# A change to a kernel

A Trainium2 kernel in raw Bass. Each change is traced through the code before it is run; then its result is given, and at the end why.

## The inputs

From the reference program:

~~~python
kernel_name = 'mk_seq_postln_d2_jaxref_r8_af3cf1'
~~~

The reference program's inputs, by name, type and shape:

~~~text
L0_attn_hidden_states: float32 [2, 1024, 128]
L0_attn_in_proj_w: float32 [512, 128]
L0_attn_conv_w: float32 [256, 4]
L0_attn_conv_b: float32 [256]
L0_attn_out_proj_w: float32 [128, 256]
L0_attn_log_dt: float32 [256]
L0_attn_A_re: float32 [256, 16]
L0_attn_A_im: float32 [256, 16]
L0_attn_C_re: float32 [256, 16]
L0_attn_C_im: float32 [256, 16]
L0_attn_D_skip: float32 [256]
L0_ffn_router_w: float32 [128, 64]
L0_ffn_router_b: float32 [64]
L0_ffn_w1: float32 [64, 128, 32]
L0_ffn_b1: float32 [64, 32]
L0_ffn_w2: float32 [64, 32, 128]
L0_ffn_b2: float32 [64, 128]
L0_ffn_sw1: float32 [2, 128, 256]
L0_ffn_sb1: float32 [2, 256]
L0_ffn_sw2: float32 [2, 256, 128]
L0_ffn_sb2: float32 [2, 128]
L1_attn_norm1_w: float32 [128]
L1_attn_norm2_w: float32 [128]
L1_attn_g_wq: float32 [128, 128]
L1_attn_g_kv_down: float32 [128, 32]
L1_attn_g_k_up: float32 [32, 32]
L1_attn_g_v_up: float32 [32, 32]
L1_attn_g_wo: float32 [128, 128]
L1_attn_l_wq: float32 [128, 128]
L1_attn_l_wk: float32 [128, 32]
L1_attn_l_wv: float32 [128, 32]
L1_attn_l_wo: float32 [128, 128]
L1_ffn_Wr: float32 [128, 8]
L1_ffn_br: float32 [8]
L1_ffn_W1: float32 [8, 128, 512]
L1_ffn_W2: float32 [8, 512, 128]
~~~

## The kernel

This version passes the check below. Parts that the changes do not touch are left out, as marked.

~~~python
import numpy as np
from contextlib import ExitStack
import concourse.bass as bass
from concourse import mybir
B, L, DM = 2, 1024, 128
T = B * L
CH = 512
NCH = T // CH
DIN, NST = 256, 16
MH = DIN // 128
Q = 32
NJ = L // Q
GC = 8
NG = MH * 32 // GC
E1, H1, ES, HS1 = 64, 32, 2, 256
KB1 = E1 * H1 // 128
KBS = ES * HS1 // 128
E2, FF2 = 8, 512
H, KVH, HD, LAT, WIN = 16, 4, 8, 32, 32
QL = 128 - WIN
NL = -(-L // QL)
LP = WIN + NL * QL
NQT = L // 128
NT = T // 128
EPS_LN, EPS_RMS = 1e-5, 1e-6
MAGIC = 12582912.0
TWO_PI = 6.283185
C1, C2 = 6.28125, 0.0019350051879882812
C3 = 2 * np.pi - C1 - C2
LOG2E, LN2H, LN2L = 1.4426950408889634, 0.693359375, -2.12194440e-4
K_Q31, K_MRE, K_MIM, K_LROW, K_JROW, K_SEL = 0, 1, 2, 3, 36, 68
K_MEAN, K_HEAD, K_DEN, K_ID, K_CAUS, K_BAND, K_N = 72, 200, 328, 456, 584, 712, 808
def constants():
# ... lines 34 to 64 left out
    first = np.tile(np.arange(E2, 0, -1, dtype=np.float32), (128, NT))
# ... lines 66 to 70 left out
def lay_out(x):
# ... lines 72 to 113 left out
    a["r2_b"] = np.tile(x["L1_ffn_br"], (128, 1))
# ... lines 115 to 118 left out
def spread(ap, axis, n):
    dims = [list(d) for d in ap.ap]
    return bass.AP(tensor=ap.tensor, offset=ap.offset, ap=dims[:axis] + [[0, n]] + dims[axis:])
def build(nc, dram, out, stages=99):
    f32, bf16, i32 = mybir.dt.float32, mybir.dt.bfloat16, mybir.dt.int32
    ALU, ACT, AX = mybir.AluOpType, mybir.ActivationFunctionType, mybir.AxisListType
    ADD, SUB, MUL = ALU.add, ALU.subtract, ALU.mult
    stack = ExitStack()
    def sem(name):
        return stack.enter_context(nc.semaphore(name))
    def sb(name, shape, dt=f32):
        return stack.enter_context(nc.sbuf_tensor(name, shape, dt))
    with stack:
        cst = sb("cst", [128, K_N])
        X = sb("X", [128, T])
        xn = sb("xn", [128, B, LP])
        work = sb("work", [128, 4 * T + 256])
        dev, sq, y0 = (work[:, n * T:(n + 1) * T] for n in range(3))
        arena = sb("arena", [128, 33000])
        wts = {name: sb("w_" + name, list(dram[name].shape)) for name in dram
               if name.split("_")[0] in ("r1", "m1", "norm", "g", "l", "r2", "sel2", "first")
               and name != "m1_w2"}
        two = [stack.enter_context(nc.psum_tensor(f"banks{i}", [128, 2, CH], f32)) for i in range(4)]
        two_banks = [two[0], two[1]]
        bank = [two[i // 2][:, i % 2, :] for i in range(8)]
        def place(at, *shape, dt=f32):
            n = int(np.prod(shape))
            words = n // (2 if dt == bf16 else 1)
            assert at + words <= 33000, (at, shape)
            v = arena[:, at:at + words]
            if dt != f32:
                v = v.bitcast(dt)
            names = "abcd"[:len(shape)]
            return v.rearrange(f"p ({' '.join(names)}) -> p {' '.join(names)}",
                               **{k: s for k, s in zip(names, shape)})
        def const(at, n, rows=128):
            return cst[0:rows, at:at + n]
        chain = {}
        def link(eng, ins):
            s = chain[eng.engine]
            s[1] += 1
            ins.then_inc(s[0], 1)
            eng.wait_ge(s[0], s[1])
# ... lines 162 to 171 left out
        normed = sem("normed")
        def tok(c):
            return slice(c * CH, (c + 1) * CH)
        def xn_tok(c):
            return xn[:, c // 2, WIN + c % 2 * CH:WIN + (c % 2 + 1) * CH]
        def pe_norm(pe, k, rms):
            if not rms:
                for c in range(NCH):
                    pe.wait_ge(resid_ready, NCH * resid_index[k] + c + 1)
                    pe.matmul(bank[c][:, :], const(K_MEAN, 128), X[:, tok(c)], start=True, stop=True)\
                        .then_inc(mean_ready, 1)
            for c in range(NCH):
                pe.wait_ge(square_ready, NCH * k + c + 1)
                pe.matmul(bank[4 + c][:, :], const(K_MEAN, 128), sq[:, tok(c)], start=True, stop=True)\
                    .then_inc(var_ready, 1)
        def act_norm(act, k, rms):
# ... lines 188 to 194 left out
                    act.wait_ge(dev_ready, ln_index[k] * NCH + c + 1)
                act.activation(sq[:, tok(c)], X[:, tok(c)] if rms else dev[:, tok(c)], ACT.Square)\
                    .then_inc(square_ready, 1)
            for c in range(NCH):
                act.wait_ge(var_ready, NCH * k + c + 1)
                link(act, act.activation(y0[:, tok(c)], bank[4 + c][:, :], ACT.Ln,
                                         bias=eps[:, rms:rms + 1]))
                act.activation(y0[:, tok(c)], y0[:, tok(c)], ACT.Exp, scale=-0.5).then_inc(guess_ready, 1)
        def rsqrt_step(dve, guess, square, tmp, eps_value):
            link(dve, dve.scalar_tensor_tensor(tmp, guess, -0.5, guess, MUL, MUL))
            link(dve, dve.scalar_tensor_tensor(tmp, square, eps_value, tmp, ADD, MUL))
            link(dve, dve.scalar_tensor_tensor(guess, tmp, 1.5, guess, ADD, MUL))
# ... lines 207 to 222 left out
        eps = sb("eps", [128, 2])
# ... lines 224 to 230 left out
        at = MH * T
# ... lines 232 to 235 left out
        EU = place(at, 64, 32); at += 2048
        EV = place(at, 64, 32); at += 2048
        F1 = place(at, 64, Q + 1); at += 64 * (Q + 1)
        F2 = place(at, 64, Q + 1); at += 64 * (Q + 1)
        TP = place(at, 64, Q); at += 2048
# ... lines 241 to 255 left out
        kd = nc.dram_tensor("taps", (4, 64, 64), f32, kind="Internal").ap()
# ... lines 257 to 340 left out
        def lookup(act, n, dst, src, func, **kw):
            act.wait_ge(tables, n)
            act.activation(dst, src, func, **kw).then_inc(looked_up, 1)
# ... lines 344 to 376 left out
        def to_turns(dve, f, w, k):
            link(dve, dve.tensor_scalar(k, w, 1 / (2 * np.pi), MAGIC, MUL, ADD))
            link(dve, dve.tensor_scalar(k, k, MAGIC, None, SUB))
            for part in (C1, C2, C3):
                link(dve, dve.scalar_tensor_tensor(w, k, -part, w, MUL, ADD))
            return dve.tensor_scalar(f, w, 1 / (2 * np.pi), None, MUL)
        def wrap(dve, v, k):
            link(dve, dve.tensor_scalar(k, v, MAGIC, MAGIC, ADD, SUB))
            link(dve, dve.tensor_tensor(v, v, k, SUB))
# ... lines 386 to 426 left out
            def cmul(re, im, ar, ai, br, bi, conj):
                link(dve, dve.tensor_tensor(t1, ar, br, MUL))
                link(dve, dve.tensor_tensor(t2, ai, bi, MUL))
                link(dve, dve.tensor_tensor(re, t1, t2, ADD if conj else SUB))
                link(dve, dve.tensor_tensor(t1, ai, br, MUL))
                link(dve, dve.tensor_tensor(t2, ar, bi, MUL))
                link(dve, dve.tensor_tensor(im, t1, t2, SUB if conj else ADD))
# ... lines 434 to 479 left out
        def act_tables(act):
            a1, f1, v1 = (w[:, 0:1024].rearrange("p (c n) -> p c n", n=NST) for w in tmpw[:3])
            mag1, s1, h1 = (w[:, 1024:2048].rearrange("p (c n) -> p c n", n=NST) for w in tmpw[:3])
            lookup(act, 1, SN2, FR2, ACT.Sin, scale=TWO_PI)
            lookup(act, 1, SH2, FR2, ACT.Sin, scale=TWO_PI / 2)
            lookup(act, 3, s1, v1, ACT.Sin, scale=TWO_PI)
            lookup(act, 3, h1, v1, ACT.Sin, scale=TWO_PI / 2)
            lookup(act, 3, mag1, a1, ACT.Exp, scale=q31)
        def act_tables2(act):
            v2, m2, s2, h2 = (w.rearrange("p (c l) -> p c l", l=Q + 1) for w in tmpw)
            lookup(act, 6, m2, m2, ACT.Exp)
            lookup(act, 6, s2, v2, ACT.Sin, scale=TWO_PI)
            lookup(act, 6, h2, v2, ACT.Sin, scale=TWO_PI / 2)
            act.wait_ge(tables, 7)
            act.activation(cos_j, sin_j, ACT.Sin, scale=TWO_PI / 2).then_inc(looked_up, 1)
            act.wait_ge(looked_up, 9)
            act.activation(sin_j, sin_j, ACT.Sin, scale=TWO_PI).then_inc(looked_up, 1)
# ... lines 497 to 578 left out
        def sp_moe1(sp):
            names = [n for n in wts]
            for n in names:
                sp.dma_start(wts[n][:, :], dram[n]).then_inc(m1_in, 16)
            sp.wait_ge(y_ready, NG)
            sp.dma_start(m1_w2, dram["m1_w2"].rearrange("p (a b) -> p a b", b=128)).then_inc(late_in, 16)
            sp.dma_start(sel1_f, dram["sel1"].rearrange("p (a b) -> p a b", b=128)).then_inc(late_in, 16)
# ... lines 586 to 593 left out
            def turn(g):
                if g == 0:
                    pe.wait_ge(cw_ready, 1)
                if g >= 2:
                    pe.wait_ge(cwt_split, g - 1)
                for t in range(4 * g, 4 * g + 4):
                    ins = pe.transpose(bank[3 + g % 2][:, 128 * (t % 4):128 * (t % 4) + 128],
                                       cw2[:, t].rearrange("p a e -> p (a e)"), const(K_ID, 128))
                ins.then_inc(cwt_ready, 1)
# ... lines 603 to 708 left out
        q9 = [place(8448 * b, H, NL * QL, dt=bf16) for b in range(B)]
        k9 = [place(16896 + 2176 * b, KVH, LP, dt=bf16) for b in range(B)]
        vt = place(21248, B * NL, KVH, 32)
        rope = place(24064, 2, L + CH)
        parts = [place(27136 + 768 * n, 3, CH, dt=bf16) for n in range(3)]
        rot = [work[:, CH * n:CH * n + CH] for n in range(3)]
        rot2 = work[:, CH * 3:CH * 4]
        rsq = [work[:, CH * n:CH * n + CH] for n in (4, 5)]
        rgs = [work[:, CH * n:CH * n + CH] for n in (6, 7)]
        rtm = work[:, CH * 8:CH * 9]
        lat = work[0:LAT, CH * 12:CH * 16]
        probs = [work[:, 2 * CH * n:2 * CH * n + 2 * CH] for n in range(3)]
        osb = [work[:, CH * n:CH * n + CH] for n in (6, 7)]
        rec = work[:, CH * 8:CH * 9]
        onrm = [work[:, CH * n:CH * n + CH] for n in (9, 10)]
        q_dram = [nc.dram_tensor(f"q_parts{n}", (3, 128, T), bf16, kind="Internal").ap() for n in range(2)]
        k_dram = [nc.dram_tensor(f"k_parts{n}", (3, 32, T), bf16, kind="Internal").ap() for n in range(2)]
        lat_ready, lat_copied, v_ready, v_copied = (sem(n) for n in ("lat_ready", "lat_copied", "v_ready", "v_copied"))
        rope_in, pr_ready, rot_ready, rsq_ready, ms_ready, gs_ready, parts_ready = (
            sem(n) for n in ("rope_in", "pr_ready", "rot_ready", "rsq_ready", "ms_ready", "gs_ready", "parts_ready"))
        parts_out = [sem(f"parts_out{n}") for n in range(3)]
        in9 = [sem(f"relayout_in{b}") for b in range(B)]
        pads = sem("pads")
        x_in = place(30000, T)
        x_kept, x_added = sem("x_kept"), sem("x_added")
        def pool_attn(pool):
            for c in range(NCH):
                pool.wait_ge(normed, NCH + c + 1)
                pool.tensor_copy(x_in[:, tok(c)], X[:, tok(c)]).then_inc(x_kept, 1)
            for c in range(NCH):
                pool.wait_ge(x_kept, c + 1)
                pool.wait_ge(normed, NCH * 3 + c + 1)
                pool.tensor_tensor(X[:, tok(c)], X[:, tok(c)], x_in[:, tok(c)], ADD).then_inc(x_added, 1)
        scores_ready, exp_done, masked, pv_done = (sem(n) for n in ("scores_ready", "exp_done", "masked", "pv_done"))
        osb_ready, den_ready, on_ready, wo_ready, added = (
            sem(n) for n in ("osb_ready", "den_ready", "on_ready", "wo_ready", "added"))
        NIT = 1 + NCH
        sends = [KVH if i == 0 else 1 for i in range(NIT)] * 2
        slot_of = [j % 3 for j in range(2 * NIT)]
        def sent(j):
            return 16 * sum(sends[m] for m in range(j + 1) if slot_of[m] == slot_of[j])
        def item_banks(i):
            return [(4, 5), (2, 3), (0, 1), (2, 3), (0, 1)][i]
        def sp_attn(sp, n):
            if n == 0:
                sp.wait_ge(normed, 2 * NCH)
            else:
                sp.wait_ge(parts_ready, NIT)
            sp.dma_start(rope, dram["rope"][n]).then_inc(rope_in, 16)
            sp.wait_ge(pads, 1)
            for i in range(NIT):
                j = NIT * n + i
                sp.wait_ge(parts_ready, j + 1)
                p = parts[slot_of[j]]
                if i == 0:
# ... lines 764 to 766 left out
                else:
                    sp.dma_start(q_dram[n][:, :, tok(i - 1)].rearrange("a r t -> r a t"), p)\
                        .then_inc(parts_out[slot_of[j]], 16)
                if i in (2, 4):
                    b = i // 2 - 1
                    for m in range(NIT * n, j + 1):
                        sp.wait_ge(parts_out[slot_of[m]], sent(m))
                    if n == 1 and b == 0:
                        sp.wait_ge(pv_done, PG)
                    for a in range(3):
                        for c in range(3):
                            r = slice((3 * a + c) * HD, (3 * a + c) * HD + HD)
                            sp.dma_start(q9[b][r, :, 0:L], q_dram[n][c, :, L * b:L * b + L]
                                         .rearrange("(h d) t -> d h t", d=HD)).then_inc(in9[b], 16)
                            sp.dma_start(k9[b][r, :, WIN:WIN + L], k_dram[n][a, :, L * b:L * b + L]
                                         .rearrange("(h d) t -> d h t", d=HD)).then_inc(in9[b], 16)
        def v_tiles(n):
            return [(b, i) for b in range(B) for i in range(NL if n else NQT)]
        def pe_proj(pe, n):
# ... lines 786 to 800 left out
            def project(i):
                j = NIT * n + i
                b0, b1 = item_banks(i)
                if i == 2:
                    pe.wait_ge(v_copied, n + 1)
                if i >= 3:
                    pe.wait_ge(rot_ready, j - 1)
                if i == 0:
                    for w, bk in ((0, b0), (32, b1)):
                        for c in range(NCH):
                            x = lat[:, tok(c)] if n == 0 else xn_tok(c)
                            ins = pe.matmul(bank[bk][32 * c:32 * c + 32, :], kv[:, w:w + 32], x, start=True, stop=True)
                else:
                    for w, bk in ((0, b0), (128, b1)):
                        ins = pe.matmul(bank[bk][:, :], q[:, w:w + 128], xn_tok(i - 1), start=True, stop=True)
                ins.then_inc(pr_ready, 1)
            def mean_square(i):
                j = NIT * n + i
                pe.wait_ge(rsq_ready, j + 1)
                if i >= 2:
                    pe.wait_ge(parts_ready, j - 1)
                pe.matmul(bank[6 + i % 2][:, :], const(K_HEAD, 128), rsq[i % 2], start=True, stop=True)\
                    .then_inc(ms_ready, 1)
            project(0)
            project(1)
# ... lines 826 to 830 left out
        def act_proj(act, n):
            if n == 0:
                for c in range(NCH):
                    act.wait_ge(lat_ready, c + 1)
                    act.activation(lat[:, tok(c)], bank[c % 2][0:LAT, :], ACT.Copy).then_inc(lat_copied, 1)
            def squares(i):
                j = NIT * n + i
                act.wait_ge(rot_ready, j + 1)
                if i >= 2:
                    act.wait_ge(ms_ready, j - 1)
                act.activation(rsq[i % 2], rot[i % 3], ACT.Square).then_inc(rsq_ready, 1)
            squares(0)
            squares(1)
            for i in range(NIT):
                j = NIT * n + i
                act.wait_ge(ms_ready, j + 1)
                if i >= 2:
                    act.wait_ge(parts_ready, j - 1)
                link(act, act.activation(rgs[i % 2], bank[6 + i % 2][:, :], ACT.Ln, bias=eps[:, 1:2]))
                act.activation(rgs[i % 2], rgs[i % 2], ACT.Exp, scale=-0.5).then_inc(gs_ready, 1)
                if i + 2 < NIT:
                    squares(i + 2)
        def dve_proj(dve, n):
            if n == 0:
                for b in range(B):
                    dve.memset(k9[b][0:9 * HD, :, 0:WIN], 0.0)
                    dve.memset(k9[b][0:9 * HD, :, WIN + L:LP], 0.0)
                    ins = dve.memset(q9[b][0:9 * HD, :, L:NL * QL], 0.0)
                ins.then_inc(pads, 1)
            else:
                dve.wait_ge(pv_done, PG)
            link(dve, dve.memset(vt, 1.0))
            if n == 1:
                for b in range(B):
                    link(dve, dve.memset(vt[0:WIN, NL * b], 0.0))
            dve.wait_ge(v_ready, n + 1)
            nt = len(v_tiles(n))
            for t0 in range(0, nt, 16):
                m = min(16, nt - t0)
                ins = dve.tensor_copy(vt[:, t0:t0 + m, :, 0:HD], bank[t0 // 16][:, 0:32 * m]
                                      .rearrange("p (t k d) -> p t k d", k=KVH, d=HD))
            ins.then_inc(v_copied, 1)
            dve.wait_ge(rope_in, 16 * (n + 1))
            def rotate(i):
                j = NIT * n + i
                b0, b1 = item_banks(i)
                at = L if i == 0 else (i - 1) % 2 * CH
                dve.wait_ge(pr_ready, j + 1)
                if j >= 3:
                    dve.wait_ge(parts_ready, j - 2 if i >= 3 else NIT * n)
                r = rot[i % 3]
                link(dve, dve.tensor_tensor(r, bank[b0][:, :], rope[:, 0, at:at + CH], MUL))
                link(dve, dve.tensor_tensor(rot2, bank[b1][:, :], rope[:, 1, at:at + CH], MUL))
                dve.tensor_tensor(r, r, rot2, ADD).then_inc(rot_ready, 1)
            def finish(i):
                j = NIT * n + i
                r, p = rot[i % 3], parts[slot_of[j]]
                dve.wait_ge(gs_ready, j + 1)
                rsqrt_step(dve, rgs[i % 2], bank[6 + i % 2][:, :], rtm, EPS_RMS)
                link(dve, dve.tensor_tensor(r, r, rgs[i % 2], MUL))
                if j >= 3:
                    dve.wait_ge(parts_out[slot_of[j]], sent(j - 3))
                link(dve, dve.tensor_copy(p[:, 0], r))
                link(dve, dve.tensor_tensor(r, r, p[:, 0], SUB))
                link(dve, dve.tensor_copy(p[:, 1], r))
                dve.tensor_tensor(p[:, 2], r, p[:, 1], SUB).then_inc(parts_ready, 1)
            rotate(0)
            rotate(1)
            for i in range(NIT):
                if i + 2 < NIT:
                    rotate(i + 2)
                finish(i)
        def tiles(n):
            if n == 0:
                return [(b, t, t + 1) for b in range(B) for t in range(NQT)]
            return [(b, t, 1) for b in range(B) for t in range(NL)]
        def pairs(n):
            return [(o, kt, hp) for o, (b, t, nk) in enumerate(tiles(n)) for kt in range(nk) for hp in range(2)]
        PG, PL = len(pairs(0)), len(pairs(1))
        width = (128, QL)
        base_s, base_o = (0, PG), (0, len(tiles(0)))
        masks_before = (0, 2 * len(tiles(0)))
        def ends(n):
            last = {}
            for s, (o, _, _) in enumerate(pairs(n)):
                last[o] = s
            return {s: o for o, s in last.items()}
        D_COPY, D_DEN, D_OUTS = 2, 3, (9, 5)
        def wo_group(n, o):
            b, t, _ = tiles(n)[o]
            per = 4 if n == 0 else 5
            w = width[n]
            count = NQT if n == 0 else NL
            first = t // per * per
            full = t % per == per - 1 or t == count - 1
            g = sum(1 for m in range(o) if wo_full(n, m))
            return (t % per) * w, full, (L * b + first * w, min(L * b + (t + 1) * w, L * b + L)), g
        def wo_full(n, o):
            b, t, _ = tiles(n)[o]
            per = 4 if n == 0 else 5
            return t % per == per - 1 or t == (NQT if n == 0 else NL) - 1
        def pe_core(pe, n):
            P, E, TL, w = pairs(n), ends(n), tiles(n), width[n]
            wo = wts["g_o" if n == 0 else "l_o"]
            def scores(s):
                o, kt, hp = P[s]
                b, t, _ = TL[o]
                if hp == 0 and kt == 0 and t == 0:
                    pe.wait_ge(in9[b], 18 * 16 * (n + 1))
                if s == 0:
                    pe.wait_ge(parts_ready, NIT * (n + 1))
                if s >= 2:
                    pe.wait_ge(exp_done, base_s[n] + s - 1)
                for kv in (2 * hp, 2 * hp + 1):
                    k0 = WIN + 128 * kt if n == 0 else QL * t
                    out_ = bank[2 * (s % 2) + kv % 2][:, 0:4 * w].rearrange("p (h q) -> p h q", h=4)
                    ins = pe.matmul(out_, k9[b][0:9 * HD, kv, k0:k0 + 128],
                                    q9[b][0:9 * HD, 4 * kv:4 * kv + 4, w * t:w * t + w], start=True, stop=True)
                ins.then_inc(scores_ready, 1)
            def values(s):
                o, kt, hp = P[s]
                b, t, nk = TL[o]
                if kt == nk - 1:
                    pe.wait_ge(masked, masks_before[n] + 2 * o + hp + 1)
                else:
                    pe.wait_ge(exp_done, base_s[n] + s + 1)
                if kt == 0 and hp == 0 and o >= 2:
                    pe.wait_ge(osb_ready, base_o[n] + o - 1)
                tile = (NQT if n == 0 else NL) * b + (kt if n == 0 else t)
                for kv in (2 * hp, 2 * hp + 1):
                    ins = pe.matmul(bank[4 + o % 2][32 * kv:32 * kv + 32, 0:4 * w], vt[:, tile, kv, :],
                                    probs[s % 3][:, (kv % 2) * CH:(kv % 2) * CH + 4 * w],
                                    start=(kt == 0), stop=(kt == nk - 1))
                ins.then_inc(pv_done, 1)
            def denominators(o):
                pe.wait_ge(osb_ready, base_o[n] + o + 1)
                if o >= 1:
                    pe.wait_ge(on_ready, base_o[n] + o)
                pe.matmul(bank[6][:, 0:4 * w], const(K_DEN, 128), osb[o % 2][:, 0:4 * w], start=True, stop=True)\
                    .then_inc(den_ready, 1)
            def outputs(o):
                at, full, cols, g = wo_group(n, o)
                pe.wait_ge(on_ready, base_o[n] + o + 1)
                if at == 0 and g >= 1:
                    if n == 0:
                        pe.wait_ge(resid_ready, NCH * 2 + g)
                    elif (g - 1) % 3 == 0:
                        pe.wait_ge(added, (g - 1) // 3 + 1)
                    else:
                        pe.wait_ge(resid_ready, NCH * 3 + (g - 1) // 3 * 2 + (g - 1) % 3)
                for h in range(4):
                    ins = pe.matmul(bank[7][:, at:at + w], wo[:, 128 * h:128 * h + 128],
                                    onrm[o % 2][:, w * h:w * h + w], start=(h == 0), stop=(h == 3))
                ins.then_inc(wo_ready, 1)
            scores(0)
            scores(1)
            for s in range(len(P) + D_OUTS[n]):
                if s < len(P):
                    values(s)
                    if s + 2 < len(P):
                        scores(s + 2)
                if s - D_DEN in E:
                    denominators(E[s - D_DEN])
                if s - D_OUTS[n] in E:
                    outputs(E[s - D_OUTS[n]])
        def act_core(act, n):
            P, E, w = pairs(n), ends(n), width[n]
            for s in range(len(P) + D_COPY):
                if s < len(P):
                    act.wait_ge(scores_ready, base_s[n] + s + 1)
                    if s >= 3:
                        act.wait_ge(pv_done, base_s[n] + s - 2)
                    k = 2 * (s % 2)
                    p = probs[s % 3].rearrange("p (k c) -> p k c", k=2)[:, :, 0:4 * w]
                    act.activation(p, two_banks[s % 2][:, :, 0:4 * w], ACT.Exp, scale=HD ** -0.5)\
                        .then_inc(exp_done, 1)
                if s - D_COPY in E:
                    o = E[s - D_COPY]
                    act.wait_ge(pv_done, base_s[n] + s - D_COPY + 1)
                    if o >= 2:
                        act.wait_ge(on_ready, base_o[n] + o - 1)
                    act.activation(osb[o % 2][:, 0:4 * w], bank[4 + o % 2][:, 0:4 * w], ACT.Copy)\
                        .then_inc(osb_ready, 1)
        def dve_core(dve, n):
            P, E, TL, w = pairs(n), ends(n), tiles(n), width[n]
            mask = const(K_CAUS, 128) if n == 0 else const(K_BAND, QL)
            for s in range(len(P) + D_OUTS[n]):
                if s < len(P) and P[s][1] == TL[P[s][0]][2] - 1:
                    dve.wait_ge(exp_done, base_s[n] + s + 1)
                    for half in range(2):
                        v = probs[s % 3][:, half * CH:half * CH + 4 * w].rearrange("p (h q) -> p h q", h=4)
                        ins = dve.tensor_tensor(v, v, spread(mask, 1, 4), MUL)
                    ins.then_inc(masked, 1)
                if s - D_DEN in E:
                    o = E[s - D_DEN]
                    dve.wait_ge(den_ready, base_o[n] + o + 1)
                    if o >= 2:
                        dve.wait_ge(wo_ready, base_o[n] + o - 1)
                    link(dve, dve.reciprocal(rec[:, 0:4 * w], bank[6][:, 0:4 * w]))
                    dve.tensor_tensor(onrm[o % 2][:, 0:4 * w], osb[o % 2][:, 0:4 * w], rec[:, 0:4 * w], MUL)\
                        .then_inc(on_ready, 1)
                if s - D_OUTS[n] in E:
                    o = E[s - D_OUTS[n]]
                    at, full, (x0, x1), g = wo_group(n, o)
                    if full:
                        dve.wait_ge(wo_ready, base_o[n] + o + 1)
                        dve.wait_ge(x_kept if n == 0 else x_added, NCH)
                        ins = dve.tensor_tensor(X[:, x0:x1], X[:, x0:x1], bank[7][:, 0:x1 - x0], ADD)
                        ins.then_inc(resid_ready if n == 0 or g % 3 > 0 else added, 1)
# ... lines 1040 to 1056 left out
            sem(n) for n in ("mb_ready", "xe_ready", "up2_ready", "gelu_done", "down2", "m2_out", "pb_ready", "pb_copied"))
        KBE = FF2 // 128
        def sp_moe2(sp):
            sp.wait_ge(pv_done, PG + 2 * NL)
            sp.dma_start(m2_w1, dram["m2_w1"]).then_inc(m2_in, 16)
            sp.dma_start(m2_w2, dram["m2_w2"].rearrange("p (a b) -> p a b", b=128)).then_inc(m2_in, 16)
        def pe_moe2(pe):
            for t in range(NT):
                pe.wait_ge(normed, NCH * 4 + t // 4 + 1)
                ins = pe.matmul(bank[0][:, 8 * t:8 * t + 8], X[:, 128 * t:128 * t + 128], r2w[:, :],
                                start=True, stop=True)
            ins.then_inc(route2_ready, 1)
            pe.wait_ge(mk_ready, 1)
            for g in range(NCH):
                if g >= 2:
                    pe.wait_ge(mt_copied, g - 1)
                for t in range(4 * g, 4 * g + 4):
                    ins = pe.transpose(bank[1 + g % 2][0:16, 128 * (t % 4):128 * (t % 4) + 128], mk2[:, t], const(K_ID, 128))
                ins.then_inc(mt_ready, 1)
            pe.wait_ge(mt_copied, NCH)
            for c in range(NCH):
                if c >= 2:
                    pe.wait_ge(pb_copied, c - 1)
                pe.matmul(bank[1 + c % 2][:, :], sel2f[:, 128 * E2:128 * E2 + 128], mt[0:16, tok(c)],
                          start=True, stop=True).then_inc(pb_ready, 1)
            pe.wait_ge(pb_copied, NCH)
            pe.wait_ge(m2_in, 32)
            def masks(n):
                c, e = n // E2, n % E2
                if n >= 1:
                    pe.wait_ge(xe_ready, n)
                pe.matmul(bank[0][:, :], selb[0:16, e, :], mtb[0:16, tok(c)], start=True, stop=True)\
                    .then_inc(mb_ready, 1)
            def up(m):
                n, k = m // KBE, m % KBE
                e = n % E2
                pe.wait_ge(xe_ready, n + 1)
                if m >= 4:
                    pe.wait_ge(gelu_done, m - 3)
                pe.matmul(bank[1 + m % 4][:, :], m2_w1[:, FF2 * e + 128 * k:FF2 * e + 128 * k + 128], xe[n % 2],
                          start=True, stop=True).then_inc(up2_ready, 1)
            def down(m):
                n, k = m // KBE, m % KBE
                c, e = n // E2, n % E2
                if e == 0 and k == 0 and c >= 2:
                    pe.wait_ge(resid_ready, NCH * 4 + c - 1)
                pe.wait_ge(gelu_done, m + 1)
                ins = pe.matmul(bank[6 + c % 2][:, :], m2_w2[:, KBE * e + k, :], ge[m % 4],
                                start=(e == 0 and k == 0), stop=(e == E2 - 1 and k == KBE - 1))
                ins.then_inc(down2, 1)
            masks(0)
            masks(1)
            M = NCH * E2 * KBE
            up(0)
            up(1)
            up(2)
            for m in range(M):
                if m + 3 < M:
                    up(m + 3)
                if m % KBE == 0 and m // KBE + 2 < NCH * E2:
                    masks(m // KBE + 2)
                down(m)
        def act_moe2(act):
            act.wait_ge(sig_in, 1)
            act.activation(rt, rt, ACT.Sigmoid).then_inc(sig_out, 1)
            for m in range(NCH * E2 * KBE):
                act.wait_ge(up2_ready, m + 1)
                if m >= 4:
                    act.wait_ge(down2, m - 3)
                act.activation(ge[m % 4], bank[1 + m % 4][:, :], ACT.Gelu).then_inc(gelu_done, 1)
# ... lines 1127 to 1146 left out
            def result(c):
                dve.wait_ge(m2_out_at(c)[0], m2_out_at(c)[1])
                t = pbx[:, tok(c)]
                link(dve, dve.tensor_tensor(t, t, bank[6 + c % 2][:, :], MUL))
                dve.tensor_tensor(X[:, tok(c)], X[:, tok(c)], t, ADD).then_inc(resid_ready, 1)
# ... lines 1152 to 1160 left out
        def m2_out_at(c):
            return down2, KBE * E2 * (c + 1)
# ... lines 1163 to 1183 left out
        def _(pool):
            if stages >= 3:
                pool_attn(pool)
# ... lines 1187 to 1238 left out
def kernel(**inputs):
    from concourse import bacc
    from concourse.bass_utils import run_bass_kernel_spmd
    nc = bacc.Bacc("TRN2", target_bir_lowering=False, num_devices=1)
    arrays = {"in_" + k: v for k, v in lay_out({k: np.asarray(v) for k, v in inputs.items()}).items()}
    dram = {k[3:]: nc.dram_tensor(k, v.shape, mybir.dt.from_np(v.dtype), kind="ExternalInput").ap()
            for k, v in arrays.items()}
    out = nc.dram_tensor("out", (DM, T), mybir.dt.float32, kind="ExternalOutput").ap()
    build(nc, dram, out)
    r = run_bass_kernel_spmd(nc, [arrays], core_ids=[0])
    return np.ascontiguousarray(np.asarray(r.results[0]["out"]).T).reshape(B, L, DM)
~~~

## The check

Each version is built for the chip and then run in the instruction-level simulator with its race detector on. The run must end, and the outputs must be finite and agree with the reference within bounds. A version can fail by a data race, a semaphore race, a deadlock, NaN or inf, wrong values, a read of memory that it has not written, or a refusal by the build. The simulator fills memory that was never written with NaN and refuses most reads of bytes that still belong to an earlier tile.

## Change 1, to the kernel above

~~~diff
--- before.py
+++ after.py
@@ -27,6 +27,7 @@
 TWO_PI = 6.283185
 C1, C2 = 6.28125, 0.0019350051879882812
 C3 = 2 * np.pi - C1 - C2
+LOG_EXP = "natural_log_exp_and_others"
 LOG2E, LN2H, LN2L = 1.4426950408889634, 0.693359375, -2.12194440e-4
 K_Q31, K_MRE, K_MIM, K_LROW, K_JROW, K_SEL = 0, 1, 2, 3, 36, 68
 K_MEAN, K_HEAD, K_DEN, K_ID, K_CAUS, K_BAND, K_N = 72, 200, 328, 456, 584, 712, 808
@@ -139,7 +140,6 @@
                if name.split("_")[0] in ("r1", "m1", "norm", "g", "l", "r2", "sel2", "first")
                and name != "m1_w2"}
         two = [stack.enter_context(nc.psum_tensor(f"banks{i}", [128, 2, CH], f32)) for i in range(4)]
-        two_banks = [two[0], two[1]]
         bank = [two[i // 2][:, i % 2, :] for i in range(8)]
         def place(at, *shape, dt=f32):
             n = int(np.prod(shape))
@@ -195,6 +195,7 @@
                     act.wait_ge(dev_ready, ln_index[k] * NCH + c + 1)
                 act.activation(sq[:, tok(c)], X[:, tok(c)] if rms else dev[:, tok(c)], ACT.Square)\
                     .then_inc(square_ready, 1)
+            act.preload_act_table_set(LOG_EXP)
             for c in range(NCH):
                 act.wait_ge(var_ready, NCH * k + c + 1)
                 link(act, act.activation(y0[:, tok(c)], bank[4 + c][:, :], ACT.Ln,
@@ -711,16 +712,16 @@
         vt = place(21248, B * NL, KVH, 32)
         rope = place(24064, 2, L + CH)
         parts = [place(27136 + 768 * n, 3, CH, dt=bf16) for n in range(3)]
-        rot = [work[:, CH * n:CH * n + CH] for n in range(3)]
-        rot2 = work[:, CH * 3:CH * 4]
-        rsq = [work[:, CH * n:CH * n + CH] for n in (4, 5)]
-        rgs = [work[:, CH * n:CH * n + CH] for n in (6, 7)]
-        rtm = work[:, CH * 8:CH * 9]
+        rot = [work[:, CH * n:CH * n + CH] for n in range(5)]
+        rot2, rtm = work[:, CH * 5:CH * 6], work[:, CH * 6:CH * 7]
+        rsq = [work[:, CH * n:CH * n + CH] for n in (7, 8)]
+        rgs = [work[:, CH * n:CH * n + CH] for n in (9, 10)]
         lat = work[0:LAT, CH * 12:CH * 16]
-        probs = [work[:, 2 * CH * n:2 * CH * n + 2 * CH] for n in range(3)]
-        osb = [work[:, CH * n:CH * n + CH] for n in (6, 7)]
-        rec = work[:, CH * 8:CH * 9]
-        onrm = [work[:, CH * n:CH * n + CH] for n in (9, 10)]
+        RING = 6
+        probs = [work[:, 2 * CH * n:2 * CH * n + 2 * CH] for n in range(RING)]
+        osb = [work[:, CH * n:CH * n + CH] for n in (12, 13)]
+        onrm = [work[:, CH * n:CH * n + CH] for n in (14, 15)]
+        rec, rec2 = place(29440, CH), place(27136, CH)
         q_dram = [nc.dram_tensor(f"q_parts{n}", (3, 128, T), bf16, kind="Internal").ap() for n in range(2)]
         k_dram = [nc.dram_tensor(f"k_parts{n}", (3, 32, T), bf16, kind="Internal").ap() for n in range(2)]
         lat_ready, lat_copied, v_ready, v_copied = (sem(n) for n in ("lat_ready", "lat_copied", "v_ready", "v_copied"))
@@ -729,17 +730,40 @@
         parts_out = [sem(f"parts_out{n}") for n in range(3)]
         in9 = [sem(f"relayout_in{b}") for b in range(B)]
         pads = sem("pads")
+        normed9, high_ready, rest_ready, mid_ready = (
+            sem(n) for n in ("item_normed", "high_ready", "rest_ready", "mid_ready"))
         x_in = place(30000, T)
         x_kept, x_added = sem("x_kept"), sem("x_added")
         def pool_attn(pool):
-            for c in range(NCH):
-                pool.wait_ge(normed, NCH + c + 1)
+            pool.wait_ge(normed, 2 * NCH)
+            for b in range(B):
+                link(pool, pool.memset(arena[64:128, 8448 * b:8448 * b + 8448], 0.0))
+                link(pool, pool.memset(arena[64:128, 16896 + 2176 * b:16896 + 2176 * b + 2176], 0.0))
+                pool.memset(k9[b][0:64, :, 0:WIN], 0.0)
+                pool.memset(k9[b][0:64, :, WIN + L:LP], 0.0)
+                pool.memset(q9[b][0:64, :, L:NL * QL], 0.0).then_inc(pads, 1)
+                pool.wait_ge(pads, b + 1)
+            for c in range(NCH):
                 pool.tensor_copy(x_in[:, tok(c)], X[:, tok(c)]).then_inc(x_kept, 1)
+            pool_parts(pool, 0)
             for c in range(NCH):
                 pool.wait_ge(x_kept, c + 1)
                 pool.wait_ge(normed, NCH * 3 + c + 1)
                 pool.tensor_tensor(X[:, tok(c)], X[:, tok(c)], x_in[:, tok(c)], ADD).then_inc(x_added, 1)
-        scores_ready, exp_done, masked, pv_done = (sem(n) for n in ("scores_ready", "exp_done", "masked", "pv_done"))
+            pool_parts(pool, 1)
+        def pool_parts(pool, n):
+            for i in range(NIT + 1):
+                if i < NIT:
+                    j = NIT * n + i
+                    pool.wait_ge(high_ready, j + 1)
+                    pool.tensor_tensor(rot[i], rot[i], parts[slot_of[j]][:, 0], SUB).then_inc(rest_ready, 1)
+                if i >= 1:
+                    j = NIT * n + i - 1
+                    pool.wait_ge(mid_ready, j + 1)
+                    pool.tensor_tensor(parts[slot_of[j]][:, 2], rot[i - 1], parts[slot_of[j]][:, 1], SUB)\
+                        .then_inc(parts_ready, 1)
+        scores_ready, exp_done, masked, pv_done, guessed = (
+            sem(n) for n in ("scores_ready", "exp_done", "masked", "pv_done", "den_guessed"))
         osb_ready, den_ready, on_ready, wo_ready, added = (
             sem(n) for n in ("osb_ready", "den_ready", "on_ready", "wo_ready", "added"))
         NIT = 1 + NCH
@@ -755,7 +779,6 @@
             else:
                 sp.wait_ge(parts_ready, NIT)
             sp.dma_start(rope, dram["rope"][n]).then_inc(rope_in, 16)
-            sp.wait_ge(pads, 1)
             for i in range(NIT):
                 j = NIT * n + i
                 sp.wait_ge(parts_ready, j + 1)
@@ -771,8 +794,9 @@
                     b = i // 2 - 1
                     for m in range(NIT * n, j + 1):
                         sp.wait_ge(parts_out[slot_of[m]], sent(m))
+                    sp.wait_ge(pads, b + 1)
                     if n == 1 and b == 0:
-                        sp.wait_ge(pv_done, PG)
+                        sp.wait_ge(pv_done, UG)
                     for a in range(3):
                         for c in range(3):
                             r = slice((3 * a + c) * HD, (3 * a + c) * HD + HD)
@@ -818,7 +842,7 @@
                 j = NIT * n + i
                 pe.wait_ge(rsq_ready, j + 1)
                 if i >= 2:
-                    pe.wait_ge(parts_ready, j - 1)
+                    pe.wait_ge(normed9, j - 1)
                 pe.matmul(bank[6 + i % 2][:, :], const(K_HEAD, 128), rsq[i % 2], start=True, stop=True)\
                     .then_inc(ms_ready, 1)
             project(0)
@@ -838,27 +862,32 @@
                 act.wait_ge(rot_ready, j + 1)
                 if i >= 2:
                     act.wait_ge(ms_ready, j - 1)
-                act.activation(rsq[i % 2], rot[i % 3], ACT.Square).then_inc(rsq_ready, 1)
+                act.activation(rsq[i % 2], rot[i], ACT.Square).then_inc(rsq_ready, 1)
+            def part(i, m):
+                j = NIT * n + i
+                act.wait_ge((normed9, rest_ready)[m], j + 1)
+                if m == 0 and j >= 3:
+                    act.wait_ge(parts_out[slot_of[j]], sent(j - 3))
+                act.activation(parts[slot_of[j]][:, m], rot[i], ACT.Copy).then_inc((high_ready, mid_ready)[m], 1)
             squares(0)
             squares(1)
-            for i in range(NIT):
-                j = NIT * n + i
-                act.wait_ge(ms_ready, j + 1)
-                if i >= 2:
-                    act.wait_ge(parts_ready, j - 1)
-                link(act, act.activation(rgs[i % 2], bank[6 + i % 2][:, :], ACT.Ln, bias=eps[:, 1:2]))
-                act.activation(rgs[i % 2], rgs[i % 2], ACT.Exp, scale=-0.5).then_inc(gs_ready, 1)
+            for i in range(NIT + 2):
+                if i < NIT:
+                    j = NIT * n + i
+                    act.wait_ge(ms_ready, j + 1)
+                    if i >= 2:
+                        act.wait_ge(normed9, j - 1)
+                    link(act, act.activation(rgs[i % 2], bank[6 + i % 2][:, :], ACT.Ln, bias=eps[:, 1:2]))
+                    act.activation(rgs[i % 2], rgs[i % 2], ACT.Exp, scale=-0.5).then_inc(gs_ready, 1)
                 if i + 2 < NIT:
                     squares(i + 2)
+                if 1 <= i <= NIT:
+                    part(i - 1, 0)
+                if i >= 2:
+                    part(i - 2, 1)
         def dve_proj(dve, n):
-            if n == 0:
-                for b in range(B):
-                    dve.memset(k9[b][0:9 * HD, :, 0:WIN], 0.0)
-                    dve.memset(k9[b][0:9 * HD, :, WIN + L:LP], 0.0)
-                    ins = dve.memset(q9[b][0:9 * HD, :, L:NL * QL], 0.0)
-                ins.then_inc(pads, 1)
-            else:
-                dve.wait_ge(pv_done, PG)
+            if n == 1:
+                dve.wait_ge(pv_done, UG)
             link(dve, dve.memset(vt, 1.0))
             if n == 1:
                 for b in range(B):
@@ -876,24 +905,18 @@
                 b0, b1 = item_banks(i)
                 at = L if i == 0 else (i - 1) % 2 * CH
                 dve.wait_ge(pr_ready, j + 1)
-                if j >= 3:
-                    dve.wait_ge(parts_ready, j - 2 if i >= 3 else NIT * n)
-                r = rot[i % 3]
+                if n:
+                    dve.wait_ge(parts_ready, NIT)
+                r = rot[i]
                 link(dve, dve.tensor_tensor(r, bank[b0][:, :], rope[:, 0, at:at + CH], MUL))
                 link(dve, dve.tensor_tensor(rot2, bank[b1][:, :], rope[:, 1, at:at + CH], MUL))
                 dve.tensor_tensor(r, r, rot2, ADD).then_inc(rot_ready, 1)
             def finish(i):
                 j = NIT * n + i
-                r, p = rot[i % 3], parts[slot_of[j]]
+                r = rot[i]
                 dve.wait_ge(gs_ready, j + 1)
                 rsqrt_step(dve, rgs[i % 2], bank[6 + i % 2][:, :], rtm, EPS_RMS)
-                link(dve, dve.tensor_tensor(r, r, rgs[i % 2], MUL))
-                if j >= 3:
-                    dve.wait_ge(parts_out[slot_of[j]], sent(j - 3))
-                link(dve, dve.tensor_copy(p[:, 0], r))
-                link(dve, dve.tensor_tensor(r, r, p[:, 0], SUB))
-                link(dve, dve.tensor_copy(p[:, 1], r))
-                dve.tensor_tensor(p[:, 2], r, p[:, 1], SUB).then_inc(parts_ready, 1)
+                dve.tensor_tensor(r, r, rgs[i % 2], MUL).then_inc(normed9, 1)
             rotate(0)
             rotate(1)
             for i in range(NIT):
@@ -904,18 +927,14 @@
             if n == 0:
                 return [(b, t, t + 1) for b in range(B) for t in range(NQT)]
             return [(b, t, 1) for b in range(B) for t in range(NL)]
-        def pairs(n):
-            return [(o, kt, hp) for o, (b, t, nk) in enumerate(tiles(n)) for kt in range(nk) for hp in range(2)]
-        PG, PL = len(pairs(0)), len(pairs(1))
+        def units(n):
+            return [(o, kt) for o, (b, t, nk) in enumerate(tiles(n)) for kt in range(nk)]
+        UG, UL = len(units(0)), len(units(1))
         width = (128, QL)
-        base_s, base_o = (0, PG), (0, len(tiles(0)))
-        masks_before = (0, 2 * len(tiles(0)))
+        base_u, base_o = (0, UG), (0, len(tiles(0)))
         def ends(n):
-            last = {}
-            for s, (o, _, _) in enumerate(pairs(n)):
-                last[o] = s
-            return {s: o for o, s in last.items()}
-        D_COPY, D_DEN, D_OUTS = 2, 3, (9, 5)
+            return {u: o for u, (o, kt) in enumerate(units(n)) if kt == tiles(n)[o][2] - 1}
+        D_COPY, D_DEN, D_GUESS, D_NORM, D_OUT = 2, 3, 4, (3, 4), (6, 6)
         def wo_group(n, o):
             b, t, _ = tiles(n)[o]
             per = 4 if n == 0 else 5
@@ -930,37 +949,37 @@
             per = 4 if n == 0 else 5
             return t % per == per - 1 or t == (NQT if n == 0 else NL) - 1
         def pe_core(pe, n):
-            P, E, TL, w = pairs(n), ends(n), tiles(n), width[n]
+            U, E, TL, w = units(n), ends(n), tiles(n), width[n]
             wo = wts["g_o" if n == 0 else "l_o"]
-            def scores(s):
-                o, kt, hp = P[s]
+            def scores(u, hp):
+                o, kt = U[u]
                 b, t, _ = TL[o]
                 if hp == 0 and kt == 0 and t == 0:
                     pe.wait_ge(in9[b], 18 * 16 * (n + 1))
-                if s == 0:
+                if u == 0:
                     pe.wait_ge(parts_ready, NIT * (n + 1))
-                if s >= 2:
-                    pe.wait_ge(exp_done, base_s[n] + s - 1)
+                else:
+                    pe.wait_ge(exp_done, 2 * (base_u[n] + u) + hp - 1)
+                k0 = WIN + 128 * kt if n == 0 else QL * t
                 for kv in (2 * hp, 2 * hp + 1):
-                    k0 = WIN + 128 * kt if n == 0 else QL * t
-                    out_ = bank[2 * (s % 2) + kv % 2][:, 0:4 * w].rearrange("p (h q) -> p h q", h=4)
-                    ins = pe.matmul(out_, k9[b][0:9 * HD, kv, k0:k0 + 128],
-                                    q9[b][0:9 * HD, 4 * kv:4 * kv + 4, w * t:w * t + w], start=True, stop=True)
+                    out_ = bank[kv][:, 0:4 * w].rearrange("p (h q) -> p h q", h=4)
+                    ins = pe.matmul(out_, k9[b][:, kv, k0:k0 + 128],
+                                    q9[b][:, 4 * kv:4 * kv + 4, w * t:w * t + w], start=True, stop=True)
                 ins.then_inc(scores_ready, 1)
-            def values(s):
-                o, kt, hp = P[s]
+            def values(u):
+                o, kt = U[u]
                 b, t, nk = TL[o]
                 if kt == nk - 1:
-                    pe.wait_ge(masked, masks_before[n] + 2 * o + hp + 1)
+                    pe.wait_ge(masked, 2 * (base_o[n] + o + 1))
                 else:
-                    pe.wait_ge(exp_done, base_s[n] + s + 1)
-                if kt == 0 and hp == 0 and o >= 2:
+                    pe.wait_ge(exp_done, 2 * (base_u[n] + u + 1))
+                if kt == 0 and o >= 2:
                     pe.wait_ge(osb_ready, base_o[n] + o - 1)
                 tile = (NQT if n == 0 else NL) * b + (kt if n == 0 else t)
-                for kv in (2 * hp, 2 * hp + 1):
+                for kv in range(KVH):
+                    p = probs[(2 * u + kv // 2) % RING]
                     ins = pe.matmul(bank[4 + o % 2][32 * kv:32 * kv + 32, 0:4 * w], vt[:, tile, kv, :],
-                                    probs[s % 3][:, (kv % 2) * CH:(kv % 2) * CH + 4 * w],
-                                    start=(kt == 0), stop=(kt == nk - 1))
+                                    p[:, kv % 2 * CH:kv % 2 * CH + 4 * w], start=(kt == 0), stop=(kt == nk - 1))
                 ins.then_inc(pv_done, 1)
             def denominators(o):
                 pe.wait_ge(osb_ready, base_o[n] + o + 1)
@@ -982,55 +1001,73 @@
                     ins = pe.matmul(bank[7][:, at:at + w], wo[:, 128 * h:128 * h + 128],
                                     onrm[o % 2][:, w * h:w * h + w], start=(h == 0), stop=(h == 3))
                 ins.then_inc(wo_ready, 1)
-            scores(0)
-            scores(1)
-            for s in range(len(P) + D_OUTS[n]):
-                if s < len(P):
-                    values(s)
-                    if s + 2 < len(P):
-                        scores(s + 2)
-                if s - D_DEN in E:
-                    denominators(E[s - D_DEN])
-                if s - D_OUTS[n] in E:
-                    outputs(E[s - D_OUTS[n]])
+            scores(0, 0)
+            scores(0, 1)
+            for u in range(len(U) + D_OUT[n]):
+                if u + 1 < len(U):
+                    scores(u + 1, 0)
+                if 1 <= u <= len(U):
+                    values(u - 1)
+                if u + 1 < len(U):
+                    scores(u + 1, 1)
+                if u - D_OUT[n] in E:
+                    outputs(E[u - D_OUT[n]])
+                if u - D_DEN in E:
+                    denominators(E[u - D_DEN])
         def act_core(act, n):
-            P, E, w = pairs(n), ends(n), width[n]
-            for s in range(len(P) + D_COPY):
-                if s < len(P):
-                    act.wait_ge(scores_ready, base_s[n] + s + 1)
-                    if s >= 3:
-                        act.wait_ge(pv_done, base_s[n] + s - 2)
-                    k = 2 * (s % 2)
-                    p = probs[s % 3].rearrange("p (k c) -> p k c", k=2)[:, :, 0:4 * w]
-                    act.activation(p, two_banks[s % 2][:, :, 0:4 * w], ACT.Exp, scale=HD ** -0.5)\
-                        .then_inc(exp_done, 1)
-                if s - D_COPY in E:
-                    o = E[s - D_COPY]
-                    act.wait_ge(pv_done, base_s[n] + s - D_COPY + 1)
+            U, E, w = units(n), ends(n), width[n]
+            for u in range(len(U) + D_GUESS):
+                for hp in range(2 if u < len(U) else 0):
+                    s = 2 * u + hp
+                    act.wait_ge(scores_ready, 2 * base_u[n] + s + 1)
+                    if s >= RING:
+                        act.wait_ge(pv_done, base_u[n] + (s - RING) // 2 + 1)
+                    p = probs[s % RING].rearrange("p (k c) -> p k c", k=2)[:, :, 0:4 * w]
+                    act.activation(p, two[hp][:, :, 0:4 * w], ACT.Exp, scale=HD ** -0.5).then_inc(exp_done, 1)
+                if n == 1 and u - D_GUESS in E:
+                    o = E[u - D_GUESS]
+                    act.wait_ge(den_ready, base_o[n] + o + 1)
+                    if o >= 1:
+                        act.wait_ge(on_ready, base_o[n] + o)
+                    link(act, act.activation(rec[:, 0:4 * w], bank[6][:, 0:4 * w], ACT.Ln))
+                    act.activation(rec[:, 0:4 * w], rec[:, 0:4 * w], ACT.Exp, scale=-1.0).then_inc(guessed, 1)
+                if u - D_COPY in E:
+                    o = E[u - D_COPY]
+                    act.wait_ge(pv_done, base_u[n] + u - D_COPY + 1)
                     if o >= 2:
                         act.wait_ge(on_ready, base_o[n] + o - 1)
                     act.activation(osb[o % 2][:, 0:4 * w], bank[4 + o % 2][:, 0:4 * w], ACT.Copy)\
                         .then_inc(osb_ready, 1)
         def dve_core(dve, n):
-            P, E, TL, w = pairs(n), ends(n), tiles(n), width[n]
-            mask = const(K_CAUS, 128) if n == 0 else const(K_BAND, QL)
-            for s in range(len(P) + D_OUTS[n]):
-                if s < len(P) and P[s][1] == TL[P[s][0]][2] - 1:
-                    dve.wait_ge(exp_done, base_s[n] + s + 1)
-                    for half in range(2):
-                        v = probs[s % 3][:, half * CH:half * CH + 4 * w].rearrange("p (h q) -> p h q", h=4)
-                        ins = dve.tensor_tensor(v, v, spread(mask, 1, 4), MUL)
-                    ins.then_inc(masked, 1)
-                if s - D_DEN in E:
-                    o = E[s - D_DEN]
-                    dve.wait_ge(den_ready, base_o[n] + o + 1)
+            U, E, TL, w = units(n), ends(n), tiles(n), width[n]
+            if n == 1:
+                dve.wait_ge(parts_out[0], sent(max(j for j in range(2 * NIT) if slot_of[j] == 0)))
+            mask = spread(spread(const(K_CAUS, 128) if n == 0 else const(K_BAND, QL), 1, 4), 1, 2)
+            for u in range(len(U) + D_OUT[n]):
+                if u < len(U) and u in E:
+                    for hp in range(2):
+                        s = 2 * u + hp
+                        dve.wait_ge(exp_done, 2 * base_u[n] + s + 1)
+                        v = probs[s % RING].rearrange("p (k c) -> p k c", k=2)[:, :, 0:4 * w]\
+                            .rearrange("p k (h q) -> p k h q", h=4)
+                        dve.tensor_tensor(v, v, mask, MUL).then_inc(masked, 1)
+                if u - D_NORM[n] in E:
+                    o = E[u - D_NORM[n]]
+                    d, r, r2 = bank[6][:, 0:4 * w], rec[:, 0:4 * w], rec2[:, 0:4 * w]
+                    if n == 0:
+                        dve.wait_ge(den_ready, base_o[n] + o + 1)
+                        link(dve, dve.reciprocal(r, d))
+                    else:
+                        dve.wait_ge(guessed, o + 1)
+                        link(dve, dve.tensor_tensor(r2, d, r, MUL))
+                        link(dve, dve.scalar_tensor_tensor(r2, r2, 2.0, r, SUB, MUL))
                     if o >= 2:
                         dve.wait_ge(wo_ready, base_o[n] + o - 1)
-                    link(dve, dve.reciprocal(rec[:, 0:4 * w], bank[6][:, 0:4 * w]))
-                    dve.tensor_tensor(onrm[o % 2][:, 0:4 * w], osb[o % 2][:, 0:4 * w], rec[:, 0:4 * w], MUL)\
+                    dve.scalar_tensor_tensor(onrm[o % 2][:, 0:4 * w], osb[o % 2][:, 0:4 * w],
+                                             1.0 if n == 0 else -1.0, r if n == 0 else r2, MUL, MUL)\
                         .then_inc(on_ready, 1)
-                if s - D_OUTS[n] in E:
-                    o = E[s - D_OUTS[n]]
+                if u - D_OUT[n] in E:
+                    o = E[u - D_OUT[n]]
                     at, full, (x0, x1), g = wo_group(n, o)
                     if full:
                         dve.wait_ge(wo_ready, base_o[n] + o + 1)
@@ -1057,7 +1094,7 @@
             sem(n) for n in ("mb_ready", "xe_ready", "up2_ready", "gelu_done", "down2", "m2_out", "pb_ready", "pb_copied"))
         KBE = FF2 // 128
         def sp_moe2(sp):
-            sp.wait_ge(pv_done, PG + 2 * NL)
+            sp.wait_ge(pv_done, UG + NL)
             sp.dma_start(m2_w1, dram["m2_w1"]).then_inc(m2_in, 16)
             sp.dma_start(m2_w2, dram["m2_w2"].rearrange("p (a b) -> p a b", b=128)).then_inc(m2_in, 16)
         def pe_moe2(pe):
~~~

### Trace

1. The diff in order.
   - `LOG_EXP` is added, and `act_norm` gains `act.preload_act_table_set(LOG_EXP)`. `two_banks` is dropped.
   - `work` is re-laid: five `rot`, then `rot2`, `rtm`, `rsq`, `rgs`, six `probs`, `osb` and `onrm`. `rec` and `rec2` go to the arena.
   - Five semaphores are added: `normed9`, `high_ready`, `rest_ready`, `mid_ready`, `guessed`.
   - Pool takes the padding memsets and two of the split steps. ACT takes the two bf16 copies.
   - SP's `pads` wait moves. `PG` becomes `UG`.
   - The core works in units (four kv heads). ACT computes a reciprocal guess for n=1. Scores use all 128 partitions.
   - `sp_moe2` waits for `UG + NL`.

2. Space. `work` has 8448 words and the last `onrm` ends at 512*16 = 8192. `q9` takes 16*1056/2 = 8448 words each, and `k9` takes 4*1088/2 = 2176 each, ending at 21248. `vt` ends at 24064, `rope` at 27136 and `parts` at 29440. `rec` is 29440..29952 and `x_in` starts at 30000. `rec2` is 27136..27648, on top of `parts[0]`. That overlap is taken up in step 9.

3. Rows 72..127 of `k9` and `q9` are now read. Who writes them? Pool's `arena[64:128, ...]` memsets cover every word of both, and `link` waits for each. The pads of rows 0..63 are then zeroed, and the last memset increments `pads`. DMAs write rows 0..71, so rows 64..71 overlap the memset; SP waits `pads >= b+1` before those DMAs, and PE waits `in9[b]` afterwards. In n=1 the zeros persist. Every byte is written and ordered. The arena's earlier users finish before `normed` 8, the value SP also waits for. The `chain` entries are in omitted lines, so whether Pool has one cannot be read.

4. Split pipeline for item j. DVE `normed9` -> ACT `high_ready` -> Pool subtracts in place, `rest_ready` -> ACT copies the middle part, `mid_ready` -> Pool writes part 2, `parts_ready`. Pool's second read of `rot` needs its own write to have landed. The Trainium skill's GPSIMD reference warns that consecutive Pool instructions are no barrier between cores; here the route through `rest_ready` and `mid_ready` waits for completion. The dtypes mix fp32 and bf16 in SBUF only, which is legal for both engines.

5. Slots of `parts`. Item 3 reuses slot 0, and `part(3,0)` waits `sent(0)` = 64. Can that deadlock? SP sends item 0 after `parts_ready` 1. Pool trip 1 needs `high_ready` 2 and `mid_ready` 1, both given by ACT trip 2, while `part(3,0)` sits in ACT trip 4. Item 4 needs item 1 sent, so Pool trip 2 needs `high_ready` 3 and `mid_ready` 2, from ACT trip 3. In n=1, item 8 needs item 5 (SP trip 0) and item 9 needs item 6 (SP trip 1, ahead of the relayout block). All are met.

6. Projection buffers. `rsq` and `rgs` keep two slots. ACT rewrites `rgs[i%2]` after `normed9 >= j-1`, which is item i-2 finished. PE rewrites bank 6+i%2 on the same count, after ACT and DVE have both read it. `squares(3)` in ACT trip 1 needs `rotate(3)`, which DVE issues after `finish(0)`, whose `gs_ready` came in ACT trip 0. `rot[i]` is single-use per n, and n=1 waits `parts_ready` 5 and `pv_done` UG. No cycle appears. Parts of `pe_proj` are left out, so its loop over items is not judged.

7. Score banks. `scores(u,hp)` waits `exp_done >= 2(base+u)+hp-1`, exactly the exp of (u-1,hp): for u=1, hp=0 that is 1; for u=35, hp=1 it is 70. Banks 2hp and 2hp+1 are `two[hp]`. For u=0 the `parts_ready` wait covers both the projection banks and Pool's reads of `rot`, before `probs` covers those words. Ring: s=6 waits `pv_done` 1, and s=7 the same, because slots 0 and 1 belong to unit 0. s=142 waits (136//2)+1 = 69, which is unit 68. The values wait for two masks per tile or for both exps.

8. Deadlock in the cores.
   - n=1, middle trip u. ACT does exps u, guess u-4, copy u-2. The guess needs den(u-4) from PE trip u-1 and `on_ready` of tile u-5 from DVE trip u-1. Copy u-2 needs tile u-4 normalised; that needs guess u-4 (ACT, just before) and outputs(u-6) in PE trip u. That PE trip needs exps u, masks u-1 and osb of u-3, all available. PE's residual wait at u is met by DVE trip u-1.
   - n=0, the tight place is batch 1: tiles end at 35, 36, 38, 41. DVE trip 41 normalises tile 9 and needs outputs(7) and den(9), both in PE trip 41, with outputs placed first. outputs(8) in PE trip 42 needs the result of tile 7 from DVE trip 41.
   - Last trips: D_OUT 6 covers the last output, 4 the last guess and 2 the last copy.

   It closes without a cycle.

9. `rec2` over `parts[0]`. Slot 0's items are 0, 3, 6, 9. DVE waits `parts_out[0]` at `sent(9)` before core n=1, and that DMA was issued after Pool's `parts_ready` 10. No reader or writer remains. `rec` is written by ACT after `on_ready` of the previous tile. For tile 0 of n=1, the n=0 readers are behind the norms.

10. Arithmetic. ACT gives r ≈ 1/d through Ln and Exp(-). Then r2 = (d·r - 2)·r, the negative of a Newton step, and `onrm` = osb·(-1)·r2, so the sign is restored. Could d be 0? `vt` has ones, and a query's own key is not in the zeroed first 32, so d > 0 provided the band mask is as its name says; its rows are left out. The n=0 form is osb·1.0·r. Bank 6 is read by ACT first, then by DVE after `guessed`, and PE rewrites it after `on_ready`, so no collision.

11. Mask operand. `spread` twice gives [p][0,2][0,4][1,w], and v is [p][512,2][w,4][1,w]: three free dims. The Trainium skill's page on scalar operands and state calls the tensor-tensor form three 3-D patterns, and partitions are carried apart, so it fits.

12. `osb` and `onrm` sit at words 6144..8191, over `lat` (rows 0..31). PE reads `lat` before the scores of n=0, and ACT writes `osb` after `pv_done`. `osb[o%2]` waits for tile o-2's `on_ready`, and `onrm` waits `wo_ready` of tile o-2. Closed.

13. Table preload. Ln and Exp share that set by the Trainium skill's ScalarE page. Whether the method accepts that name rests with the builder; the Trainium skill does not say. `UG + NL` is the end of batch 0 in n=1 (11 units), matching the old `PG + 2*NL`.

14. Weighing. No printed line yields a fault. The riskiest new access is the write of `rec2` over `parts[0]`, closed by the wait for `parts_out[0]` at `sent(9)`; next is Pool's zeroing of rows 64..127, closed by `pads`. What remains open is Pool's entry in `chain`, whether the preload call is accepted, and the left-out parts of `pe_proj` and the band mask's rows. The forecast is a pass.

Verdict before the run: it passes the check (chance of passing: 83 in 100).

### Result

The version passed the check.

## Why change 1 passed

A near version failed with a data race:

~~~text
RaceCondition: Serialization hazard (Pool instruction with Q7 core 0 writing SBUF partitions 64-79 then Pool instruction with Q7 core 4 writing SBUF partitions 64-79): the earlier instruction is Pool instruction #11 and engine Pool is only synchronized with Pool instructions through #4 when the current instruction issues; two Q7 cores both reading, or both writing, the same 16 SBUF partitions at the same time can corrupt data and hang the Pool engine (seen on trn2 hardware). Make the Pool engine wait for the earlier instruction's completion before it issues the current one.
Earlier instruction:
[cut]
~~~

From that version to this one:

~~~diff
--- before.py
+++ after.py
@@ -738,9 +738,10 @@
             pool.wait_ge(normed, 2 * NCH)
             for b in range(B):
-                pool.memset(arena[64:128, 8448 * b:8448 * b + 8448], 0.0)
-                pool.memset(arena[64:128, 16896 + 2176 * b:16896 + 2176 * b + 2176], 0.0)
+                link(pool, pool.memset(arena[64:128, 8448 * b:8448 * b + 8448], 0.0))
+                link(pool, pool.memset(arena[64:128, 16896 + 2176 * b:16896 + 2176 * b + 2176], 0.0))
                 pool.memset(k9[b][0:64, :, 0:WIN], 0.0)
                 pool.memset(k9[b][0:64, :, WIN + L:LP], 0.0)
                 pool.memset(q9[b][0:64, :, L:NL * QL], 0.0).then_inc(pads, 1)
+                pool.wait_ge(pads, b + 1)
             for c in range(NCH):
                 pool.tensor_copy(x_in[:, tok(c)], X[:, tok(c)]).then_inc(x_kept, 1)
@@ -1010,8 +1011,8 @@
                 if u + 1 < len(U):
                     scores(u + 1, 1)
+                if u - D_OUT[n] in E:
+                    outputs(E[u - D_OUT[n]])
                 if u - D_DEN in E:
                     denominators(E[u - D_DEN])
-                if u - D_OUT[n] in E:
-                    outputs(E[u - D_OUT[n]])
         def act_core(act, n):
             U, E, w = units(n), ends(n), width[n]
@@ -1040,4 +1041,6 @@
         def dve_core(dve, n):
             U, E, TL, w = units(n), ends(n), tiles(n), width[n]
+            if n == 1:
+                dve.wait_ge(parts_out[0], sent(max(j for j in range(2 * NIT) if slot_of[j] == 0)))
             mask = spread(spread(const(K_CAUS, 128) if n == 0 else const(K_BAND, QL), 1, 4), 1, 2)
             for u in range(len(U) + D_OUT[n]):
~~~

The easiest place to break was Pool's mix of start partitions. By the settled rule, Q7 cores count from the operand's start partition. `pool.memset(arena[64:128, ...], 0.0)` therefore has core 0 on partitions 64-79. The 128-partition `pool.tensor_copy(x_in[:, tok(c)], X[:, tok(c)])` starts at 0, so core 4 has those partitions. The message decides the case: two Q7 cores writing the same 16 partitions must be separated by a wait for the earlier instruction's completion.

The near version issued both `arena[64:128]` memsets of each `b` with no semaphore, and no Pool wait stood between them and the copies. Its message names core 0, then core 4, on 64-79. The likely pair is a `b` = 1 arena memset and the first `x_in` copy; the text is cut and does not name it.

Here `link(pool, pool.memset(arena[64:128, ...], 0.0))` increments and waits before Pool's next instruction. The three memsets on `[0:64]` keep cores 0 to 3 on 0-63, as the copy does, and `pool.wait_ge(pads, b + 1)` holds Pool until the last of them completes. The GPSIMD page agrees that consecutive Pool instructions are no barrier between cores. A chip was not run.

The trace in hindsight. The forecast was right. Step 3 came nearest: it noted that "`link` waits for each", but used this for the DMA overlap on rows 64..71 and never mapped cores for starts 64 and 0. Step 4 cited the core warning only for `rot`. Step 14's "closed by `pads`" covers the DMA order; the core hazard is closed by Pool's own waits, in `link` and on `pads`. The pass settles that Pool's `chain` entry exists and that the preload call is accepted. Steps 3, 6 and 10 leaned on left-out lines: earlier arena users, `pe_proj` and the mask constant.

To carry over. When Pool instructions with different start partitions touch the same partitions, map each to its Q7 cores from its own start. Where two cores both read, or both write, one group of 16, check that Pool waits for the earlier instruction's completion, even if the bytes differ.
